# A change to a kernel

A Trainium2 kernel in raw Bass. Each change is traced through the code before it is run; then its result is given, and at the end why.

## The inputs

From the reference program:

~~~python
kernel_name = 'mk_adaln_ffn_d1_seqx_r2_bef02c'
_drawn_inputs = setup_inputs
def setup_inputs(seed: int=0):
    np.random.seed(seed)
    _w = jnp.asarray
    def _rec_inputs():
        import jax
        import jax.numpy as jnp
        _rk = jax.random.key(seed)
        x = -0.000125 + 0.9999 * jax.random.normal(jax.random.fold_in(_rk, 1), (8, 512, 2048), jnp.float32)
        _lenS = 512 - jax.random.randint(jax.random.fold_in(_rk, 7), (8,), 0, max(1, 512 // 4) + 1, jnp.int32)
        _lenS2 = 512 - jax.random.randint(jax.random.fold_in(_rk, 8), (8,), 0, max(1, 512 // 4) + 1, jnp.int32)
        itok_B_3_7 = jax.random.randint(jax.random.fold_in(_rk, 11), (8,), 3, 8, jnp.int32)
        return (x, itok_B_3_7)
    x, itok_B_3_7 = _rec_inputs()
    def _L0_cond_setup():
        import jax, jax.numpy as jnp
        import numpy as np
        RANK = 16
        ALPHA = 16.0
        SCALING = ALPHA / RANK
        N_ADAPTERS = 8
        IN_F = 2048
        OUT_F = 2048
        BATCH = 4
        SEQ = 1024
        key = jax.random.key(seed)
        kx, ka, kb, ki = jax.random.split(key, 4)
        x = jax.random.normal(kx, (BATCH, SEQ, IN_F), dtype=jnp.float32)
        A = jax.random.normal(ka, (N_ADAPTERS, OUT_F, RANK), dtype=jnp.float32) * 0.02
        B = jax.random.normal(kb, (N_ADAPTERS, RANK, IN_F), dtype=jnp.float32) * 0.02
        adapter_ids = jax.random.randint(ki, (BATCH,), 0, N_ADAPTERS, dtype=jnp.int32)
        return {'x': x, 'A': A, 'B': B, 'adapter_ids': adapter_ids}
    _L0_cond_all = _L0_cond_setup()
    _L0_cond_in = {k: v for k, v in _L0_cond_all.items() if k in ('A', 'B')}
    del _L0_cond_all
    def _L0_ffn_setup():
        import jax, jax.numpy as jnp
        import numpy as np
        TOP_K = 2
        SCALING = 32.0 / 64.0
        key = jax.random.key(seed)
        ks = jax.random.split(key, 6)
        Bsz, S, Din, Dout, R, E = (4, 1024, 2048, 2048, 64, 16)
        x = jax.random.normal(ks[0], (Bsz, S, Din), dtype=jnp.float32)
        base_w = jax.random.normal(ks[1], (Dout, Din), dtype=jnp.float32) * 0.02
        base_b = jax.random.normal(ks[2], (Dout,), dtype=jnp.float32) * 0.02
        A = jax.random.normal(ks[3], (R, Din), dtype=jnp.float32) * (1.0 / np.sqrt(Din))
        B = jax.random.normal(ks[4], (E, Dout, R), dtype=jnp.float32) * 0.02
        router_w = jax.random.normal(ks[5], (E, Din), dtype=jnp.float32) * 0.02
        return {'x': x, 'base_w': base_w, 'base_b': base_b, 'A': A, 'B': B, 'router_w': router_w}
    _L0_ffn_all = _L0_ffn_setup()
    _L0_ffn_in = {k: v for k, v in _L0_ffn_all.items() if k in ('base_w', 'base_b', 'A', 'B', 'router_w')}
    del _L0_ffn_all
    return {'x': x, 'itok_B_3_7': itok_B_3_7, 'L0_cond_A': _L0_cond_in['A'], 'L0_cond_B': _L0_cond_in['B'], 'L0_ffn_base_w': _L0_ffn_in['base_w'], 'L0_ffn_base_b': _L0_ffn_in['base_b'], 'L0_ffn_A': _L0_ffn_in['A'], 'L0_ffn_B': _L0_ffn_in['B'], 'L0_ffn_router_w': _L0_ffn_in['router_w']}
def setup_inputs(seed=0):
    import zlib
    import numpy as np
    out = dict(_drawn_inputs(seed))
    spreads = {}
    factors = {'L0_ffn_base_b': 2.768, 'L0_ffn_A': 8.0, 'L0_ffn_B': 8.0, 'L0_ffn_router_w': 8.0}
    for name, (base, spread) in spreads.items():
        noise = np.random.default_rng([zlib.crc32(name.encode()), seed]).standard_normal(out[name].shape)
        drawn = base * np.exp(spread * noise) if base else spread * noise
        out[name] = jnp.asarray(drawn.astype(out[name].dtype))
    for name, factor in factors.items():
        out[name] = (out[name] * factor).astype(out[name].dtype)
    return out
~~~

## The kernel

This version passes the check below. Parts that the changes do not touch are left out, as marked.

~~~python
from contextlib import ExitStack
import concourse.bass as bass
from concourse import mybir
F32 = mybir.dt.float32
F32R = mybir.dt.float32r
I32 = mybir.dt.int32
U32 = mybir.dt.uint32
ALU = mybir.AluOpType
ACT = mybir.ActivationFunctionType
AX = mybir.AxisListType
P = 128
BANK = 512
RING = 8
XRING = 8
def adaln_ffn(nc, x, itok, cond_A, cond_B, base_w, base_b, ffn_A, ffn_B, router_w, out):
    NB, T, D = x.shape
    NAD, _, RK = cond_A.shape
    E, O, R = ffn_B.shape
    NT = T // P
    NC = D // BANK
    KD = D // P
    KC = KD // NC
    OC = O // BANK
    EH = E // 2
    NP = E // 2
    MT = OC * NT
    assert T == BANK and NB * RK == P and NAD * RK == P and 2 * R == P and EH * RK == P and D == O
    W_GROUPS = O // (NT * P)
    PIECES = 2 * W_GROUPS
    NW = PIECES * KD
    TB_R, TB = 2 * RK, 3 * RK
    SQ = 32
    RS = (R + E + SQ - 1) // SQ
    NQ = P // SQ
    BK = 2 * RK
    ET = BANK // P
    EG = 4
    GROUPS = E // EG * OC
    PER_C = E // EG
    WB = 4
    WN = BANK // 2
# ... lines 42 to 50 left out
    with ExitStack() as ctx:
        def sb(name, shape, dt=F32):
            return ctx.enter_context(nc.sbuf_tensor(name, shape, dt))
        def sem(name):
            return ctx.enter_context(nc.semaphore(name))
        def f32(ap):
            return ap.bitcast(F32)
        g_dram = nc.dram_tensor("g_hilo", (2, P, O), F32, kind="Internal").ap()
# ... lines 59 to 62 left out
        with (nc.sbuf_tensor("early", [P, 2, RING, WN], F32) as early,
              nc.sbuf_tensor("early_u", [P, 2, 2, EG, ET * R], F32) as early_u):
# ... lines 65 to 71 left out
        xT = sb("xT", [P, XRING, T])
# ... lines 73 to 76 left out
        bxp = tmp[:, 0, :]
        bx = sb("bx", [P, T])
        ident = sb("ident", [P, P])
        spread = sb("spread", [P, 2, P], F32R)
# ... lines 81 to 87 left out
        ssum = sb("ssum", [P, NT])
        rs = sb("rs", [P, NT])
        top = sb("top", [P, NT, 8])
        xh = xT[:, :, :].rearrange("p a (h m) -> p (a h) m", h=2)
        sel = xT[:, 0, 0:NT * 2 * E].rearrange("p (t k e) -> p t k e", t=NT, k=2)
        comb = xT[:, 1, 0:NT * E].rearrange("p (t e) -> p t e", t=NT)
        wt2 = xT[:, 1, 128:128 + 2 * NT].rearrange("p (t k) -> p t k", t=NT)
        topf = xT[:, 1, 256:256 + 2 * NT].rearrange("p (t k) -> p t k", t=NT)
        topi = xT[:, 1, 384:384 + 8 * NT].bitcast(U32).rearrange("p (t k) -> p t k", t=NT)
        combk = xT[:, 2:4, :].rearrange("p a (t e k) -> p (a t) e k", e=E, k=RK)
        flat = bexpT[:, :, :, :].rearrange("p c a o -> p (c a o)")
        def carve(at, n):
            return flat[:, at:at + n]
        conda_q = carve(0, D).rearrange("p (n f) -> p n f", n=NAD)
# ... lines 102 to 111 left out
        BR = O // P
# ... lines 113 to 116 left out
        ps = ctx.enter_context(nc.psum_tensor("ps", [P, 8, BANK], F32))
        HB, ACC, MISC, BXB = 2, 4, 6, 7
# ... lines 119 to 135 left out
        s_xe, s_bxq = sem("x_transposed"), sem("bx_products")
        s_bxhi, s_bxlo = sem("bx_partial_hi"), sem("bx_partial_lo")
        s_bxp, s_lg, s_rep, s_bx = sem("bx_partial"), sem("logits"), sem("bx_spread"), sem("bx_copied")
        s_lm, s_exp, s_comb, s_ct = sem("logits_minus_max"), sem("exp"), sem("comb"), sem("comb_transposed")
# ... lines 140 to 145 left out
        DVE_PER_FRONT = 17
        def need(eng, s, v):
            if v > 0:
                eng.wait_ge(s, v)
        class Batch:
            def __init__(self, n):
                self.n, self.half, self.q = n, n // 2, n % 2
        def batches(step):
            for n in range(NB):
                step(Batch(n), Batch(n + 1) if n + 1 < NB else None)
        def is_last(f):
            return f.n + 1 >= NB
        X_AT = {82 + 3 * j // 2: j for j in range(KD)}
        BX_AFTER = {90: 4, 101: 8}
        SLOT_AT = {103: 8, 106: 9, 109: 10, 112: 11, 115: 12, 119: 13, 123: 14}
        SLOT_LAG = 4
        GA_AFTER, SEL_AFTER = 42, 62
        BT_AT, FA_AT, GA_AT, SEL_AT = 24, 36, 56, 72
        H_AFTER = 122
        E_AT = {30: 0, 50: 1, 62: 2, 74: 3, 82: 4, 88: 5, 92: 6, 99: 7, 107: 8, 116: 9}
        E_LATE = {0: 10, 1: 11, 2: 12, 3: 13, 5: 14, 6: 15}
        E_SLOT = (0, 1, 2, 4, 3, 0, 1, 2, 0, 1, 3, 4, 5, 6, 0, 1)
        E_LOAD_AT = {31: 3, 32: 4, 51: 5, 62: 6, 63: 7, 89: 8, 93: 9, 102: 10, 103: 11, 106: 12, 110: 13, 117: 14, 120: 15}
        PIECE_AT, X0_AT = {26: 5, 51: 6, 64: 7}, 32
        GLO_AT = 40
        XRES_AT, XQ_AT = {81: 0, 97: 1, 112: 2, 119: 3}, 108
        EB = 0
        WIDE_FROM = 2 * NT
        def e_bank(g):
            return EB if g >= len(E_AT) or g % 2 else HB
        def e_where(g):
            return g // PER_C, g % 2, g // 2 % 2
        def e_users(g):
            return [k for k in range(g) if E_SLOT[k] == E_SLOT[g]]
# ... lines 180 to 191 left out
        def load_small(eng, qs):
            for q in qs:
                eng.dma_start(ffna_q[q * SQ:(q + 1) * SQ, 0:R // SQ, :], ffna_v[q]).then_inc(s_small, 16)
                eng.dma_start(ffna_q[q * SQ:q * SQ + E, R // SQ, :], router_w[:, q * BANK:(q + 1) * BANK])\
                   .then_inc(s_small, 16)
        def load_cond_b(eng, qs):
            for q in qs:
                eng.dma_start(condb_q[q * SQ:(q + 1) * SQ], condb_v[q]).then_inc(s_condb, 16)
        T_FIRST = {m: (2 * m, 2 * m + 1) for m in range(8)}
        T_AHEAD = {12: (0,), 13: (1,), 14: (2,), 15: (3, 4)}
        T_AT = {0: (5, 6), 1: (7,), 4: (8, 9), 5: (10, 11), 6: (12, 13), 7: (14, 15)}
        REFILL_AT = {4: 0, 8: 1}
        def bx_before(m):
            return {4: range(0, KD), 8: range(KD, 2 * KD)}.get(m, ())
        def ring_place(f, j):
            return (j + KD // 2) % KD if f.n > 1 else j
        H_LO_AT = 1
        BXP_AT = 8
        SPREAD_AT, MAX_AT, EXP_AT, TOP_AT, COMB_AT, COMBK_AT = 9, 9, 9, 10, 11, 12
        REP_AT, CT_AT = 10, 13
        UP_AT = {13: 0, 14: 1}
        def load_xquad(eng, b, g, qs):
            for q in qs:
                eng.dma_start(xquad[q * SQ:(q + 1) * SQ, g], x_q[b, g, q]).then_inc(s_xquad[g], 16)
        def load_x0(eng, qs):
            for q in qs:
                eng.dma_start(xquad0[q * SQ:(q + 1) * SQ], x_0[q]).then_inc(s_x0[q // 2], 16)
        def load_w(eng, n, qs):
            need(eng, s_wt, (n - WB + 1) * KD)
            for q in qs:
                eng.dma_start(w_in[n % WB][q * SQ:(q + 1) * SQ], w_q[n, q]).then_inc(s_load[q // 2][n % WB], 16)
        def load_xres(eng, b, c):
            eng.dma_start(xres[:, :, c * BANK:(c + 1) * BANK],
                          x_v[b, :, :, c * BANK:(c + 1) * BANK]).then_inc(s_xres[c], 16)
        def load_first_xres(eng, k, h):
            eng.wait_ge(s_wt, (5 + k % 2) * KD)
            half = slice(h * (P // 2), (h + 1) * (P // 2))
            ts, cols = slice(k % 2 * 2, k % 2 * 2 + 2), slice(k // 2 * 2 * BANK, (k // 2 + 1) * 2 * BANK)
            eng.dma_start(xres[half, ts, cols], x_v[0, half, ts, cols]).then_inc(s_xres[k], 16)
        def xquad_free(eng, f, g):
            eng.wait_ge(s_xe, (2 * f.n + g + 1) * KD)
        def load_cond_a(eng, h):
            half = slice(h * (P // 2), (h + 1) * (P // 2))
            eng.dma_start(conda_q[half], condA_q[half]).then_inc(s_conda, 16)
        def tile_bank(n, m):
            return (ACC, ACC + 1)[m % 2] if n * MT + m < WIDE_FROM else (ACC, ACC + 1, EB, EB + 1)[m % 4]
        def adapter(eng, b):
            return eng.value_load(tok[0:1, b:b + 1], min_val=0, max_val=NAD - 1)
        block = ctx.enter_context(nc.Block())
        @block.sync
        def _(sp):
            def store_g(g):
                sp.wait_ge(s_glo, g + 1)
                sp.dma_start(g_dram[:, :, g * BANK:(g + 1) * BANK].rearrange("l p o -> p l o"),
                             g_out[g]).then_inc(s_gst[g], 16)
# ... lines 247 to 305 left out
            def step(b, f):
                for c in range(OC):
                    if f is None and c == OC - 1:
                        for t in range(NT):
                            sp.wait_ge(s_out, b.n * MT + NT * c + t + 1)
                            sp.dma_start(out_v[b.n, :, t, c * BANK:(c + 1) * BANK],
                                         xres[:, t, c * BANK:(c + 1) * BANK]).then_inc(s_store[c], 16)
                        continue
                    if f is not None and c < 2 and not is_last(f):
                        xquad_free(sp, f, c)
                        load_xquad(sp, f.n + 1, c, range(0, NQ // 2))
                    sp.wait_ge(s_out, b.n * MT + NT * (c + 1))
                    sp.dma_start(out_v[b.n, :, :, c * BANK:(c + 1) * BANK],
                                 xres[:, :, c * BANK:(c + 1) * BANK]).then_inc(s_store[c], 16)
                    if f is None:
                        continue
                    load_gm(f.n, c)
                    if c > 0:
                        reload(b, f, c - 1)
                if f is not None:
                    reload(b, f, OC - 1)
            def reload(b, f, c):
                sp.wait_ge(s_store[c], b.n * 16 + 16)
                load_xres(sp, f.n, c)
# ... lines 330 to 333 left out
        def _(pool):
            pool.memset(ffna_q[:, R // SQ, :], 0.0).then_inc(s_const, 1)
            pool.wait_ge(s_const, 1)
            pool.memset(ident[:, :], 0.0).then_inc(s_idn, 1)
            pool.wait_ge(s_idn, 1)
            pool.affine_select(out=ident[:, :], in_=ident[:, :], compare_op=ALU.not_equal, fill=1.0, base=0,
                               pattern=[[-1, P]], channel_multiplier=1).then_inc(s_idn, 1)
            fills = [(f32(gm_r[64:P, :]), 0.0), (table[:, :, :], 0.0), (f32(sbx_r[64:P, :, :]), 1.0)]
            pool.wait_ge(s_idn, 2)
            for n, (where, value) in enumerate(fills):
                pool.memset(where, value).then_inc(s_const, 1)
                pool.wait_ge(s_const, n + 2)
            pool.iota(iota_e[:, :], [[1, E]], base=0, channel_multiplier=0,
                      allow_small_or_imprecise_dtypes=True).then_inc(s_iota, 1)
            pool.wait_ge(s_iota, 1)
            pool.wait_ge(s_tok, 16)
            ids = [adapter(pool, b) for b in range(NB)]
            pool.wait_ge(s_bias, 16)
            pool.tensor_copy(bias_n[:, 1, :].bitcast(F32R), bias_n[:, 0, :]).then_inc(s_biashi, 1)
            pool.wait_ge(s_biashi, 1)
            pool.tensor_tensor(bias_n[:, 2, :].bitcast(F32R), bias_n[:, 0, :], bias_n[:, 1, :], ALU.subtract)\
                .then_inc(s_biaslo, 1)
            pool.wait_ge(s_bT, KC)
            pool.wait_ge(s_biaslo, 1)
            for b in range(NB):
                pool.tensor_copy(bT[:, :, b // 2, b % 2 * RK:(b % 2 + 1) * RK],
                                 bT_all[:, :, bass.ds(ids[b], 1), :].rearrange("p j n k -> p j (n k)"))\
                    .then_inc(s_bsel, 1)
            def front(f):
                pool.wait_ge(s_table, 4)
                need(pool, s_h, (f.n - 1) * 2 * OC)
                need(pool, s_lg, f.n - 1)
                pool.tensor_copy(cur[:, f.q, :], table[:, f.n, :]).then_inc(s_cur, 1)
                pool.wait_ge(s_cur, f.n + 1)
                pool.wait_ge(s_sbhi, f.n + 1)
                pool.tensor_tensor(sbx_r[32:64, f.q, :], bx[32:64, :], f32(sbx_r[32:64, f.q, :]), ALU.subtract)\
                    .then_inc(s_sblo, 1)
                pool.wait_ge(s_sblo, f.n + 1)
                if f.n == 0:
                    pool.wait_ge(s_ef, max(g for g in range(GROUPS) if E_SLOT[g] == 2) + 1)
                for h in range(2):
                    pool.wait_ge(s_uhi, f.n * 2 + h + 1)
                    pool.tensor_tensor(u_r[:, f.q, 1, h, :], tmp[:, h, :], f32(u_r[:, f.q, 0, h, :]),
                                       ALU.subtract).then_inc(s_ulo, 1)
            pool.wait_ge(s_biaslo, 1)
            front(Batch(0))
            def step(b, f):
                if f is not None:
                    front(f)
            batches(step)
        @block.scalar
        def _(act):
            def copy(dst, src):
                return act.activation(dst, src, ACT.Copy)
# ... lines 388 to 402 left out
            def copy_experts(g):
                act.wait_ge(s_ef, g + 1)
                for at, there, count in ((0, s_a, NB), (0, s_bT, KC), (1, s_fat, 2), (1, s_sm, 1),
                                         (2, s_xe, 2 * KD)):
                    if g == PER_C * at:
                        act.wait_ge(there, count)
                c, q, i = e_where(g)
                src = ps[:, e_bank(g):e_bank(g) + 2, :].rearrange("p b o -> p (b o)")\
                    .rearrange("p (a h m) -> p a m h", a=EG, h=2)
                dst = bexpT[q * R:(q + 1) * R, c, i * EG:(i + 1) * EG, :].rearrange("r a (m h l) -> r l a m h", h=2, l=2)
                for l in range(2):
                    ins = copy(dst[:, l], src[l * R:(l + 1) * R])
                ins.then_inc(s_ec, 1)
            def last_g_hi():
                g = W_GROUPS - 1
                act.wait_ge(s_wmm, NW)
                act.wait_ge(s_ulo, 2)
                copy(g_out[g][:, 0, :].bitcast(F32R), ps[:, ACC + g % 2, :]).then_inc(s_ghi, 1)
            def h_hi(b, c):
                for h in range(2):
                    act.wait_ge(s_h, (b.n * OC + c) * 2 + h + 1)
                    if h == 0:
                        need(act, s_acc, (b.n * OC + c - 1) * NT)
                    copy(h_r[:, c % 2, 0, h, :], ps[:, HB + h, :]).then_inc(s_hhi, 1)
            def slot(f, m, refill=True):
                if refill and m in REFILL_AT and not is_last(f):
                    xquad_free(act, f, REFILL_AT[m])
                    load_xquad(act, f.n + 1, REFILL_AT[m], range(NQ // 2, NQ))
                if m == BXP_AT:
                    act.wait_ge(s_bxq, (f.n + 1) * 2 * KD)
                    if f.n < 2:
                        act.wait_ge(s_gst[2 * f.n + 1], 16)
                    need(act, s_ulo, f.n * 2)
                    copy(bxp, ps[:, BXB, :]).then_inc(s_bxp, 1)
                    need(act, s_rep, f.n)
                    copy(bxs_r[:, 0, :], ps[:, BXB, :]).then_inc(s_bxhi, 1)
                if m == EXP_AT:
                    act.wait_ge(s_lm, f.n + 1)
                    act.activation(ex[:, :, :], ex[:, :, :], ACT.Exp).then_inc(s_exp, 1)
                if m == REP_AT:
                    act.wait_ge(s_rep, f.n + 1)
                    need(act, s_up, f.n * 2)
                    need(act, s_sblo, f.n)
                    copy(bx[:, :], ps[:, BXB, :]).then_inc(s_bx, 1)
                    act.wait_ge(s_bx, f.n + 1)
                    need(act, s_acc, (f.n - 1) * MT)
                    copy(sbx_r[0:64, f.q, :], bx[0:64, :]).then_inc(s_sbhi, 1)
                if m == COMBK_AT:
                    act.wait_ge(s_comb, f.n + 1)
                    for a in range(2):
                        copy(combk[:, 2 * a:2 * a + 2].rearrange("p t e k -> p (t e) k"),
                             comb[:, 2 * a:2 * a + 2].rearrange("p t e -> p (t e)").unsqueeze(2)
                             .to_broadcast([P, 2 * E, RK])).then_inc(s_combk, 1)
                if m in UP_AT:
                    h = UP_AT[m]
                    act.wait_ge(s_up, f.n * 2 + h + 1)
                    if f.n == 1:
                        act.wait_ge(s_ef, GROUPS)
                    copy(u_r[:, f.q, 0, h, :], tmp[:, h, :]).then_inc(s_uhi, 1)
            first = Batch(0)
            for n in range(NW):
# ... lines 464 to 474 left out
                if n in E_AT:
                    copy_experts(E_AT[n])
                if n in SLOT_AT:
                    if SLOT_AT[n] in UP_AT:
                        act.wait_ge(s_gst[2], 16)
                    slot(first, SLOT_AT[n], False)
            act.wait_ge(s_wmm, NW)
            h_hi(first, 0)
            last_g_hi()
            act.wait_ge(s_wt, NW)
            load_xquad(act, 1, 1, (2, 3))
            def step(b, f):
                for c in range(OC):
                    for t in range(NT):
                        if t == H_LO_AT:
                            if c < OC - 1:
                                h_hi(b, c + 1)
                            elif f is not None:
                                h_hi(f, 0)
                        if b.n == 0 and c * NT + t in E_LATE:
                            copy_experts(E_LATE[c * NT + t])
                        if f is not None:
                            slot(f, c * NT + t)
            batches(step)
        @block.vector
        def _(dve):
# ... lines 501 to 511 left out
            def take_a():
                dve.wait_ge(s_conda, 32)
                for b in range(NB):
                    dve.tensor_copy(a_t[:, :, b * RK:(b + 1) * RK],
                                    conda_q[:, bass.ds(ids[b], 1), :].rearrange("p n (r k) -> p (n r) k", k=RK))\
                       .then_inc(s_a, 1)
            def ffna_transposes():
                dve.wait_ge(s_small, 2 * NQ * 16)
                by_r = ffna_q.rearrange("p t (l r) -> p r t l", l=SQ)
                to_r = ffnaT.rearrange("p r (t l) -> p r t l", l=SQ)
                for h in range(2):
                    part = slice(h * KD // 2, (h + 1) * KD // 2)
                    dve.transpose(to_r[:, part], by_r[:, part]).then_inc(s_fat, 1)
# ... lines 525 to 534 left out
            def b_transposes():
                dve.wait_ge(s_condb, 16 * NQ)
                for i in range(KC):
                    dve.transpose(bT_all[:, 4 * i:4 * i + 4, :, :].rearrange("p j n k -> p j (n k)")
                                  .rearrange("p j (t l) -> p j t l", l=SQ),
                                  condb_q[:, :, i * P:(i + 1) * P].rearrange("p t (j l) -> p j t l", l=SQ))\
                       .then_inc(s_bT, 1)
# ... lines 542 to 557 left out
            def take_g(g):
                dve.wait_ge(s_wmm, (g + 1) * 2 * KD)
                if g >= 2:
                    dve.wait_ge(s_gst[g - 2], 16)
                dve.tensor_copy(g_out[g][:, 0, :].bitcast(F32R), ps[:, ACC + g % 2, :]).then_inc(s_ghi, 1)
                g_lo(g)
            def g_lo(g):
                dve.wait_ge(s_ghi, g + 1)
                dve.tensor_tensor(g_out[g][:, 1, :].bitcast(F32R), ps[:, ACC + g % 2, :], g_out[g][:, 0, :],
                                  ALU.subtract).then_inc(s_glo, 1)
            def h_lo(b, c):
                for h in range(2):
                    dve.wait_ge(s_hhi, (b.n * OC + c) * 2 + h + 1)
                    dve.tensor_tensor(h_r[:, c % 2, 1, h, :], ps[:, HB + h, :], f32(h_r[:, c % 2, 0, h, :]),
                                      ALU.subtract).then_inc(s_hlo, 1)
            def x_transpose(f, k):
                g, j = k // KD, k % KD
                place = ring_place(f, j)
                cols = slice(j * SQ, (j + 1) * SQ)
                if f.n == 0:
                    src = xquad0[:, g * KD // 2:(g + 1) * KD // 2, cols]
                    if k == 0:
                        for half in range(2):
                            dve.wait_ge(s_x0[half], NQ // 2 * 16)
                else:
                    src = xquad[:, g, :, cols]
                    if j == 0:
                        dve.wait_ge(s_xquad[g], f.n * NQ * 16)
                if g == 0 and place == 0:
                    need(dve, s_ct, f.n * 2)
                if f.n < 2 and g == 0 and j in (KD // 2, 3 * KD // 4):
                    dve.wait_ge(s_ef, [e for e in range(GROUPS) if E_SLOT[e] == j // 4 + 1][f.n] + 1)
                need(dve, s_bxq, f.n * 2 * KD + (0 if f.n == 2 and g == 0 else k - KD + 1))
                dve.transpose(xh[:, place, :].rearrange("p (t l) -> p t l", l=SQ), src).then_inc(s_xe, 1)
            def slot(f, m, x_too=True):
                base = f.n * DVE_PER_FRONT
                at = {MAX_AT: 0, TOP_AT: 1, COMB_AT: 10}.get(m, 0)
                count = [at]
                def link(ins):
                    count[0] += 1
                    return ins.then_inc(s_dve, 1)
                def after(n=None):
                    dve.wait_ge(s_dve, base + (count[0] if n is None else n))
                def wide(ap):
                    return ap.unsqueeze(2).to_broadcast([P, NT, E])
                for j in (T_FIRST if f.n == 1 else T_AT).get(m, ()) if x_too else ():
                    x_transpose(f, 2 * j)
                    x_transpose(f, 2 * j + 1)
                if m == MAX_AT:
                    dve.wait_ge(s_bxp, f.n + 1)
                    dve.wait_ge(s_bxhi, f.n + 1)
                    dve.tensor_tensor(bxs_r[:, 1, :], bxp, f32(bxs_r[:, 0, :]), ALU.subtract).then_inc(s_bxlo, 1)
                    dve.wait_ge(s_lg, f.n + 1)
                    lg = ps[:, MISC, 0:NT * E].rearrange("p (t e) -> p t e", t=NT)
                    link(dve.tensor_reduce(mx[:, :], lg, AX.X, ALU.max))
                    after()
                    dve.tensor_tensor(ex[:, :, :], lg, wide(mx[:, :]), ALU.subtract).then_inc(s_lm, 1)
                if m == TOP_AT:
                    dve.wait_ge(s_exp, f.n + 1)
                    link(dve.tensor_reduce(ssum[:, :], ex[:, :, :], AX.X, ALU.add))
                    after()
# ... lines 619 to 630 left out
                            link(ins)
                    link(dve.scalar_tensor_tensor(out=rs[:, :], in0=top[:, :, 0], scalar=1e-6, in1=top[:, :, 1],
                                                  op0=ALU.add, op1=ALU.add))
                if m == COMB_AT:
                    after()
                    link(dve.reciprocal(ssum[:, :], rs[:, :]))
                    link(dve.tensor_copy(topf[:, :, :], topi[:, :, 0:2]))
# ... lines 638 to 645 left out
                        link(dve.tensor_tensor(sel[:, :, k, :], sel[:, :, k, :], wide(wt2[:, :, k]), ALU.mult))
                    after()
                    dve.tensor_tensor(comb[:, :, :], sel[:, :, 0, :], sel[:, :, 1, :], ALU.add).then_inc(s_comb, 1)
                if m in UP_AT:
                    h = UP_AT[m]
                    dve.wait_ge(s_ct, f.n * 2 + h + 1)
                    dve.wait_ge(s_bx, f.n + 1)
                    need(dve, s_ulo, f.n * 2 - 2 + h + 1)
# ... lines 654 to 656 left out
            for n in range(NW):
# ... lines 658 to 674 left out
                if n >= GLO_AT and n % (2 * KD) == GLO_AT % (2 * KD):
                    take_g(n // (2 * KD) - 1)
                if n - SLOT_LAG in SLOT_AT:
                    slot(first, SLOT_AT[n - SLOT_LAG], False)
            h_lo(first, 0)
            g_lo(W_GROUPS - 1)
            def step(b, f):
                for c in range(OC):
                    for t in range(NT):
                        m = c * NT + t
                        if t == H_LO_AT:
                            if c < OC - 1:
                                h_lo(b, c + 1)
                            elif f is not None:
                                h_lo(f, 0)
                        if f is not None and m == MT - 1:
                            slot(f, m)
                        dve.wait_ge(s_acc, b.n * MT + m + 1)
                        if b.n == 0 and m % 2 == 0:
                            dve.wait_ge(s_xres[c // 2 * 2 + t // 2], 32)
                        elif t == 0:
                            dve.wait_ge(s_xres[c], b.n * 16 + 32)
                        xs = xres[:, t, c * BANK:(c + 1) * BANK]
                        dve.tensor_tensor(xs, ps[:, tile_bank(b.n, m), :], xs, ALU.add).then_inc(s_out, 1)
                        if f is not None and m < MT - 1:
                            slot(f, m)
                        if b.n + 2 < NB:
                            for j in T_AHEAD.get(m, ()):
                                x_transpose(Batch(b.n + 2), 2 * j)
                                x_transpose(Batch(b.n + 2), 2 * j + 1)
            batches(step)
        @block.tensor
        def _(pe):
            pe.wait_ge(s_idn, 2)
            def flip(bank, at, src, n=P):
                return pe.transpose(ps[:, bank, at:at + n], src, ident[0:n, 0:n])
            def w_product(n):
# ... lines 712 to 719 left out
            def expert_flips(g):
                pe.wait_ge(s_ein[E_SLOT[g]], 32 * (len(e_users(g)) + 1))
                need(pe, s_ec, g - 1 if g < len(E_AT) else g)
                for k in range(2 * EG):
                    ins = flip(e_bank(g) + k // 4, k % 4 * P, e_in[E_SLOT[g]][:, k // 2, k % 2 * P:(k % 2 + 1) * P])
                ins.then_inc(s_ef, 1)
            def ga_products():
                pe.wait_ge(s_fat, 2)
                for s in range(KD):
                    ins = pe.matmul(ps[0:R + E, MISC, 0:P], ffnaT[:, s, 0:R + E], a_t[:, s, :], start=(s == 0),
                                    stop=(s == KD - 1))
                ins.then_inc(s_sm, 1)
            def sel_products():
                pe.wait_ge(s_grs, 1)
                for b in range(NB):
                    ins = pe.matmul(ps[:, MISC, P + b * E:P + (b + 1) * E], grT[:, b].rearrange("e g k -> e (g k)"),
                                    ident[0:E, 0:E], start=True, stop=True)
                ins.then_inc(s_sel, 1)
            def h_products(b, c):
                pe.wait_ge(s_cur, b.n + 1)
                if b.n == 0:
                    pe.wait_ge(s_ec, max(PER_C * (c + 1), len(E_AT) - 1))
                for h in range(2):
                    need(pe, s_hlo, (b.n * OC + c - 1) * 2 + h + 1)
                    for j in range(4):
                        ins = pe.matmul(ps[32 * j:32 * j + 32, HB + h, :], cur[:, b.q, 0:2 * RK],
                                        bexpT[:, c, 4 * h + j, :], start=True, stop=True)
                    ins.then_inc(s_h, 1)
            def tile_products(b, c, t):
                m = c * NT + t
                acc = ps[:, tile_bank(b.n, m), :]
                if b.n == 0 and m == 0:
                    pe.wait_ge(s_biasrow, 32)
                if m == 0:
                    pe.wait_ge(s_ulo, b.n * 2 + 2)
                    pe.wait_ge(s_sblo, b.n + 1)
                if t == 0:
                    pe.wait_ge(s_gm[c], b.n * 64 + 64)
                    pe.wait_ge(s_hlo, (b.n * OC + c) * 2 + 2)
                if b.n == 0 and m == 1:
                    pe.wait_ge(s_glo, W_GROUPS)
                if b.n * MT + m < WIDE_FROM + 2:
                    need(pe, s_out, b.n * MT + m - 1)
                else:
                    pe.wait_ge(s_out, b.n * MT + m - 3)
                if b.n == 0 and m == WIDE_FROM + 2:
                    pe.wait_ge(s_ec, GROUPS)
                tok_t = slice(t * P, (t + 1) * P)
                for h in range(2):
                    hi, lo = h_r[:, c % 2, 0, h, :], h_r[:, c % 2, 1, h, :]
                    pe.matmul(acc, u_r[:, b.q, 0, h, tok_t], hi, start=(h == 0), stop=False)
                    pe.matmul(acc, u_r[:, b.q, 0, h, tok_t], lo, start=False, stop=False)
                    pe.matmul(acc, u_r[:, b.q, 1, h, tok_t], hi, start=False, stop=False)
                pe.matmul(acc, sbx_r[:, b.q, tok_t], gm_r[:, c * BANK:(c + 1) * BANK], start=False, stop=True)\
                  .then_inc(s_acc, 1)
            def bx_products(f, m):
                for k in bx_before(m):
                    g, j = k // KD, k % KD
                    if k == 0:
                        need(pe, s_up, f.n * 2)
                        pe.wait_ge(s_bsel, NB)
                    pe.wait_ge(s_xe, f.n * 2 * KD + k + 1)
                    at = j % NQ * SQ
                    pe.matmul(ps[at:at + BK, BXB, g * (T // 2):(g + 1) * (T // 2)], bT[:, j, f.half, :],
                              xh[:, ring_place(f, j), :], start=(j < NQ), stop=(j >= KD - NQ)).then_inc(s_bxq, 1)
            def slot(f, m):
                if m == SPREAD_AT:
                    pe.wait_ge(s_bxp, f.n + 1)
                    pe.wait_ge(s_cur, f.n + 1)
                    for t in range(NT):
                        ins = pe.matmul(ps[:, MISC, t * E:(t + 1) * E], bxp[:, t * P:(t + 1) * P],
                                        cur[:, f.q, TB_R:TB_R + E], start=True, stop=True)
                    ins.then_inc(s_lg, 1)
                if m == REP_AT:
                    pe.wait_ge(s_bxhi, f.n + 1)
                    pe.wait_ge(s_bxlo, f.n + 1)
                    pe.matmul(ps[:, BXB, :], spread[:, f.q, :], bxs_r[:, 0, :], start=True, stop=False)
                    pe.matmul(ps[:, BXB, :], spread[:, f.q, :], bxs_r[:, 1, :], start=False, stop=True)\
                      .then_inc(s_rep, 1)
                if m == CT_AT:
                    pe.wait_ge(s_combk, f.n * 2 + 2)
                    for h in range(2):
                        if h == 1:
                            pe.wait_ge(s_bx, f.n + 1)
                        for t in range(NT):
                            w = combk[:, t, h * EH:(h + 1) * EH, :].rearrange("p e k -> p (e k)")
                            ins = flip((MISC, BXB)[h], t * P, w)
                        ins.then_inc(s_ct, 1)
# ... lines 808 to 823 left out
            def step(b, f):
                for c in range(OC):
                    if c < OC - 1:
                        h_products(b, c + 1)
                    elif f is not None:
                        h_products(f, 0)
                    for t in range(NT):
                        if f is not None:
                            bx_products(f, c * NT + t)
                        tile_products(b, c, t)
                        if b.n == 0 and c * NT + t in E_LATE:
                            expert_flips(E_LATE[c * NT + t])
                        if f is not None:
                            slot(f, c * NT + t)
            batches(step)
_INS = ["x", "itok_B_3_7", "L0_cond_A", "L0_cond_B", "L0_ffn_base_w", "L0_ffn_base_b", "L0_ffn_A", "L0_ffn_B",
        "L0_ffn_router_w"]
def kernel(**inputs):
# ... lines 842 to 846 left out
    for name in _INS:
        a = np.ascontiguousarray(inputs[name])
        arrays[f"in_{name}"] = a
        args.append(nc.dram_tensor(f"in_{name}", a.shape, mybir.dt.from_np(a.dtype), kind="ExternalInput").ap())
    shape = inputs["x"].shape
    args.append(nc.dram_tensor("out_0", shape, F32, kind="ExternalOutput").ap())
# ... lines 853 to 856 left out
~~~

## The check

Each version is built for the chip and then run in the instruction-level simulator with its race detector on. The run must end, and the outputs must be finite and agree with the reference within bounds. A version can fail by a data race, a semaphore race, a deadlock, NaN or inf, wrong values, a read of memory that it has not written, or a refusal by the build. The simulator fills memory that was never written with NaN and refuses most reads of bytes that still belong to an earlier tile.

## Change 1, to the kernel above

~~~diff
--- before.py
+++ after.py
@@ -1,3 +1,4 @@
+from collections import namedtuple
 from contextlib import ExitStack
 import concourse.bass as bass
 from concourse import mybir
@@ -88,13 +89,14 @@
         ssum = sb("ssum", [P, NT])
         rs = sb("rs", [P, NT])
         top = sb("top", [P, NT, 8])
+        router = sb("router", [P, 4, T])
         xh = xT[:, :, :].rearrange("p a (h m) -> p (a h) m", h=2)
-        sel = xT[:, 0, 0:NT * 2 * E].rearrange("p (t k e) -> p t k e", t=NT, k=2)
-        comb = xT[:, 1, 0:NT * E].rearrange("p (t e) -> p t e", t=NT)
-        wt2 = xT[:, 1, 128:128 + 2 * NT].rearrange("p (t k) -> p t k", t=NT)
-        topf = xT[:, 1, 256:256 + 2 * NT].rearrange("p (t k) -> p t k", t=NT)
-        topi = xT[:, 1, 384:384 + 8 * NT].bitcast(U32).rearrange("p (t k) -> p t k", t=NT)
-        combk = xT[:, 2:4, :].rearrange("p a (t e k) -> p (a t) e k", e=E, k=RK)
+        sel = router[:, 0, 0:NT * 2 * E].rearrange("p (t k e) -> p t k e", t=NT, k=2)
+        comb = router[:, 1, 0:NT * E].rearrange("p (t e) -> p t e", t=NT)
+        wt2 = router[:, 1, 128:128 + 2 * NT].rearrange("p (t k) -> p t k", t=NT)
+        topf = router[:, 1, 256:256 + 2 * NT].rearrange("p (t k) -> p t k", t=NT)
+        topi = router[:, 1, 384:384 + 8 * NT].bitcast(U32).rearrange("p (t k) -> p t k", t=NT)
+        combk = router[:, 2:4, :].rearrange("p a (t e k) -> p (a t) e k", e=E, k=RK)
         flat = bexpT[:, :, :, :].rearrange("p c a o -> p (c a o)")
         def carve(at, n):
             return flat[:, at:at + n]
@@ -156,7 +158,7 @@
         def is_last(f):
             return f.n + 1 >= NB
         X_AT = {82 + 3 * j // 2: j for j in range(KD)}
-        BX_AFTER = {90: 4, 101: 8}
+        BX_AFTER = {90: (0, KD), 101: (KD, 2 * KD)}
         SLOT_AT = {103: 8, 106: 9, 109: 10, 112: 11, 115: 12, 119: 13, 123: 14}
         SLOT_LAG = 4
         GA_AFTER, SEL_AFTER = 42, 62
@@ -197,19 +199,44 @@
         def load_cond_b(eng, qs):
             for q in qs:
                 eng.dma_start(condb_q[q * SQ:(q + 1) * SQ], condb_v[q]).then_inc(s_condb, 16)
-        T_FIRST = {m: (2 * m, 2 * m + 1) for m in range(8)}
-        T_AHEAD = {12: (0,), 13: (1,), 14: (2,), 15: (3, 4)}
-        T_AT = {0: (5, 6), 1: (7,), 4: (8, 9), 5: (10, 11), 6: (12, 13), 7: (14, 15)}
-        REFILL_AT = {4: 0, 8: 1}
-        def bx_before(m):
-            return {4: range(0, KD), 8: range(KD, 2 * KD)}.get(m, ())
-        def ring_place(f, j):
-            return (j + KD // 2) % KD if f.n > 1 else j
+        LATE_AT = MT // 4
+        X_GROUPS = (11, 22)
+        def x_transposes(b, m):
+            if b == 0:
+                n, at = (1, 4 * m) if m < 8 else (2, 4 * (m - 10))
+                return [(n, at + i) for i in range(4) if 0 <= at < 2 * KD // n]
+            if b == 1 and m < 6:
+                return [(2, k) for k in range(KD + (0, 3, 6, 9, 12, 14)[m], KD + (3, 6, 9, 12, 14, 16)[m])]
+            if b == 1:
+                per, at = (2, 2 * (m - 6)) if m < 12 else (3, 12 + 3 * (m - 12))
+                return [(3, k) for k in range(at, at + per)]
+            if m < LATE_AT:
+                return [(b + 1, 2 * KD - 2 * LATE_AT + 2 * m + i) for i in range(2)]
+            return [(b + 2, 2 * (m - LATE_AT) + i) for i in range(2)]
+        def bx_groups(b, m):
+            a, e = X_GROUPS
+            if b == 0:
+                groups = {4: (1, (0, KD)), 8: (1, (KD, 2 * KD))}
+            elif b == 1:
+                groups = {0: (2, (0, KD)), 6: (2, (KD, 2 * KD)), 12: (3, (0, a))}
+            else:
+                groups = {0: (b + 1, (a, e)), 4: (b + 1, (e, 2 * KD)), 12: (b + 2, (0, a))}
+            return [groups[m]] if m in groups else []
+        def refills(b, m):
+            if b == 0:
+                return {4: [(2, 0)], 8: [(2, 1)]}.get(m, [])
+            if b == 1:
+                return {0: [(3, 0)], 8: [(3, 1)], 12: [(4, 0)]}.get(m, [])
+            return {4: [(b + 2, 1)], 12: [(b + 3, 0)]}.get(m, [])
+        def present(wanted):
+            return [p for p in wanted if p[0] < NB]
         H_LO_AT = 1
-        BXP_AT = 8
-        SPREAD_AT, MAX_AT, EXP_AT, TOP_AT, COMB_AT, COMBK_AT = 9, 9, 9, 10, 11, 12
-        REP_AT, CT_AT = 10, 13
-        UP_AT = {13: 0, 14: 1}
+        Steps = namedtuple("Steps", "bxp bx_lo logits peak exp spread top comb comb_k flips u")
+        FIRST_STEPS = Steps(8, 9, 9, 9, 9, 10, 10, 11, 12, 13, {13: (0,), 14: (1,)})
+        SECOND_STEPS = Steps(6, 6, 7, 7, 7, 7, 8, 9, 10, 11, {11: (0, 1)})
+        LATER_STEPS = Steps(4, 5, 7, 7, 7, 7, 8, 9, 10, 11, {11: (0, 1)})
+        def steps_of(f):
+            return (FIRST_STEPS, FIRST_STEPS, SECOND_STEPS, LATER_STEPS)[min(f.n, 3)]
         def load_xquad(eng, b, g, qs):
             for q in qs:
                 eng.dma_start(xquad[q * SQ:(q + 1) * SQ, g], x_q[b, g, q]).then_inc(s_xquad[g], 16)
@@ -228,8 +255,8 @@
             half = slice(h * (P // 2), (h + 1) * (P // 2))
             ts, cols = slice(k % 2 * 2, k % 2 * 2 + 2), slice(k // 2 * 2 * BANK, (k // 2 + 1) * 2 * BANK)
             eng.dma_start(xres[half, ts, cols], x_v[0, half, ts, cols]).then_inc(s_xres[k], 16)
-        def xquad_free(eng, f, g):
-            eng.wait_ge(s_xe, (2 * f.n + g + 1) * KD)
+        def xquad_free(eng, n, g):
+            eng.wait_ge(s_xe, (2 * n - 1 + g) * KD)
         def load_cond_a(eng, h):
             half = slice(h * (P // 2), (h + 1) * (P // 2))
             eng.dma_start(conda_q[half], condA_q[half]).then_inc(s_conda, 16)
@@ -311,9 +338,9 @@
                             sp.dma_start(out_v[b.n, :, t, c * BANK:(c + 1) * BANK],
                                          xres[:, t, c * BANK:(c + 1) * BANK]).then_inc(s_store[c], 16)
                         continue
-                    if f is not None and c < 2 and not is_last(f):
-                        xquad_free(sp, f, c)
-                        load_xquad(sp, f.n + 1, c, range(0, NQ // 2))
+                    for n, g in present(refills(b.n, c * NT)):
+                        xquad_free(sp, n, g)
+                        load_xquad(sp, n, g, range(0, NQ // 2))
                     sp.wait_ge(s_out, b.n * MT + NT * (c + 1))
                     sp.dma_start(out_v[b.n, :, :, c * BANK:(c + 1) * BANK],
                                  xres[:, :, c * BANK:(c + 1) * BANK]).then_inc(s_store[c], 16)
@@ -424,11 +451,9 @@
                     if h == 0:
                         need(act, s_acc, (b.n * OC + c - 1) * NT)
                     copy(h_r[:, c % 2, 0, h, :], ps[:, HB + h, :]).then_inc(s_hhi, 1)
-            def slot(f, m, refill=True):
-                if refill and m in REFILL_AT and not is_last(f):
-                    xquad_free(act, f, REFILL_AT[m])
-                    load_xquad(act, f.n + 1, REFILL_AT[m], range(NQ // 2, NQ))
-                if m == BXP_AT:
+            def slot(f, m):
+                at = steps_of(f)
+                if m == at.bxp:
                     act.wait_ge(s_bxq, (f.n + 1) * 2 * KD)
                     if f.n < 2:
                         act.wait_ge(s_gst[2 * f.n + 1], 16)
@@ -436,10 +461,10 @@
                     copy(bxp, ps[:, BXB, :]).then_inc(s_bxp, 1)
                     need(act, s_rep, f.n)
                     copy(bxs_r[:, 0, :], ps[:, BXB, :]).then_inc(s_bxhi, 1)
-                if m == EXP_AT:
+                if m == at.exp:
                     act.wait_ge(s_lm, f.n + 1)
                     act.activation(ex[:, :, :], ex[:, :, :], ACT.Exp).then_inc(s_exp, 1)
-                if m == REP_AT:
+                if m == at.spread:
                     act.wait_ge(s_rep, f.n + 1)
                     need(act, s_up, f.n * 2)
                     need(act, s_sblo, f.n)
@@ -447,14 +472,13 @@
                     act.wait_ge(s_bx, f.n + 1)
                     need(act, s_acc, (f.n - 1) * MT)
                     copy(sbx_r[0:64, f.q, :], bx[0:64, :]).then_inc(s_sbhi, 1)
-                if m == COMBK_AT:
+                if m == at.comb_k:
                     act.wait_ge(s_comb, f.n + 1)
                     for a in range(2):
                         copy(combk[:, 2 * a:2 * a + 2].rearrange("p t e k -> p (t e) k"),
                              comb[:, 2 * a:2 * a + 2].rearrange("p t e -> p (t e)").unsqueeze(2)
                              .to_broadcast([P, 2 * E, RK])).then_inc(s_combk, 1)
-                if m in UP_AT:
-                    h = UP_AT[m]
+                for h in at.u.get(m, ()):
                     act.wait_ge(s_up, f.n * 2 + h + 1)
                     if f.n == 1:
                         act.wait_ge(s_ef, GROUPS)
@@ -475,9 +499,9 @@
                 if n in E_AT:
                     copy_experts(E_AT[n])
                 if n in SLOT_AT:
-                    if SLOT_AT[n] in UP_AT:
+                    if SLOT_AT[n] in FIRST_STEPS.u:
                         act.wait_ge(s_gst[2], 16)
-                    slot(first, SLOT_AT[n], False)
+                    slot(first, SLOT_AT[n])
             act.wait_ge(s_wmm, NW)
             h_hi(first, 0)
             last_g_hi()
@@ -493,6 +517,9 @@
                                 h_hi(f, 0)
                         if b.n == 0 and c * NT + t in E_LATE:
                             copy_experts(E_LATE[c * NT + t])
+                        for n, g in present(refills(b.n, c * NT + t)):
+                            xquad_free(act, n, g)
+                            load_xquad(act, n, g, range(NQ // 2, NQ))
                         if f is not None:
                             slot(f, c * NT + t)
             batches(step)
@@ -572,7 +599,6 @@
                                       ALU.subtract).then_inc(s_hlo, 1)
             def x_transpose(f, k):
                 g, j = k // KD, k % KD
-                place = ring_place(f, j)
                 cols = slice(j * SQ, (j + 1) * SQ)
                 if f.n == 0:
                     src = xquad0[:, g * KD // 2:(g + 1) * KD // 2, cols]
@@ -583,16 +609,14 @@
                     src = xquad[:, g, :, cols]
                     if j == 0:
                         dve.wait_ge(s_xquad[g], f.n * NQ * 16)
-                if g == 0 and place == 0:
-                    need(dve, s_ct, f.n * 2)
                 if f.n < 2 and g == 0 and j in (KD // 2, 3 * KD // 4):
                     dve.wait_ge(s_ef, [e for e in range(GROUPS) if E_SLOT[e] == j // 4 + 1][f.n] + 1)
-                need(dve, s_bxq, f.n * 2 * KD + (0 if f.n == 2 and g == 0 else k - KD + 1))
-                dve.transpose(xh[:, place, :].rearrange("p (t l) -> p t l", l=SQ), src).then_inc(s_xe, 1)
-            def slot(f, m, x_too=True):
+                need(dve, s_bxq, f.n * 2 * KD + k - KD + 1)
+                dve.transpose(xh[:, j, :].rearrange("p (t l) -> p t l", l=SQ), src).then_inc(s_xe, 1)
+            def slot(f, m):
                 base = f.n * DVE_PER_FRONT
-                at = {MAX_AT: 0, TOP_AT: 1, COMB_AT: 10}.get(m, 0)
-                count = [at]
+                at = steps_of(f)
+                count = [{at.top: 1, at.comb: 10}.get(m, 0)]
                 def link(ins):
                     count[0] += 1
                     return ins.then_inc(s_dve, 1)
@@ -600,19 +624,17 @@
                     dve.wait_ge(s_dve, base + (count[0] if n is None else n))
                 def wide(ap):
                     return ap.unsqueeze(2).to_broadcast([P, NT, E])
-                for j in (T_FIRST if f.n == 1 else T_AT).get(m, ()) if x_too else ():
-                    x_transpose(f, 2 * j)
-                    x_transpose(f, 2 * j + 1)
-                if m == MAX_AT:
+                if m == at.bx_lo:
                     dve.wait_ge(s_bxp, f.n + 1)
                     dve.wait_ge(s_bxhi, f.n + 1)
                     dve.tensor_tensor(bxs_r[:, 1, :], bxp, f32(bxs_r[:, 0, :]), ALU.subtract).then_inc(s_bxlo, 1)
+                if m == at.peak:
                     dve.wait_ge(s_lg, f.n + 1)
                     lg = ps[:, MISC, 0:NT * E].rearrange("p (t e) -> p t e", t=NT)
                     link(dve.tensor_reduce(mx[:, :], lg, AX.X, ALU.max))
                     after()
                     dve.tensor_tensor(ex[:, :, :], lg, wide(mx[:, :]), ALU.subtract).then_inc(s_lm, 1)
-                if m == TOP_AT:
+                if m == at.top:
                     dve.wait_ge(s_exp, f.n + 1)
                     link(dve.tensor_reduce(ssum[:, :], ex[:, :, :], AX.X, ALU.add))
                     after()
@@ -631,7 +653,7 @@
                             link(ins)
                     link(dve.scalar_tensor_tensor(out=rs[:, :], in0=top[:, :, 0], scalar=1e-6, in1=top[:, :, 1],
                                                   op0=ALU.add, op1=ALU.add))
-                if m == COMB_AT:
+                if m == at.comb:
                     after()
                     link(dve.reciprocal(ssum[:, :], rs[:, :]))
                     link(dve.tensor_copy(topf[:, :, :], topi[:, :, 0:2]))
@@ -646,8 +668,7 @@
                         link(dve.tensor_tensor(sel[:, :, k, :], sel[:, :, k, :], wide(wt2[:, :, k]), ALU.mult))
                     after()
                     dve.tensor_tensor(comb[:, :, :], sel[:, :, 0, :], sel[:, :, 1, :], ALU.add).then_inc(s_comb, 1)
-                if m in UP_AT:
-                    h = UP_AT[m]
+                for h in at.u.get(m, ()):
                     dve.wait_ge(s_ct, f.n * 2 + h + 1)
                     dve.wait_ge(s_bx, f.n + 1)
                     need(dve, s_ulo, f.n * 2 - 2 + h + 1)
@@ -675,7 +696,7 @@
                 if n >= GLO_AT and n % (2 * KD) == GLO_AT % (2 * KD):
                     take_g(n // (2 * KD) - 1)
                 if n - SLOT_LAG in SLOT_AT:
-                    slot(first, SLOT_AT[n - SLOT_LAG], False)
+                    slot(first, SLOT_AT[n - SLOT_LAG])
             h_lo(first, 0)
             g_lo(W_GROUPS - 1)
             def step(b, f):
@@ -687,8 +708,6 @@
                                 h_lo(b, c + 1)
                             elif f is not None:
                                 h_lo(f, 0)
-                        if f is not None and m == MT - 1:
-                            slot(f, m)
                         dve.wait_ge(s_acc, b.n * MT + m + 1)
                         if b.n == 0 and m % 2 == 0:
                             dve.wait_ge(s_xres[c // 2 * 2 + t // 2], 32)
@@ -696,12 +715,10 @@
                             dve.wait_ge(s_xres[c], b.n * 16 + 32)
                         xs = xres[:, t, c * BANK:(c + 1) * BANK]
                         dve.tensor_tensor(xs, ps[:, tile_bank(b.n, m), :], xs, ALU.add).then_inc(s_out, 1)
-                        if f is not None and m < MT - 1:
+                        if f is not None:
                             slot(f, m)
-                        if b.n + 2 < NB:
-                            for j in T_AHEAD.get(m, ()):
-                                x_transpose(Batch(b.n + 2), 2 * j)
-                                x_transpose(Batch(b.n + 2), 2 * j + 1)
+                        for n, k in present(x_transposes(b.n, m)):
+                            x_transpose(Batch(n), k)
             batches(step)
         @block.tensor
         def _(pe):
@@ -772,8 +789,8 @@
                     pe.matmul(acc, u_r[:, b.q, 1, h, tok_t], hi, start=False, stop=False)
                 pe.matmul(acc, sbx_r[:, b.q, tok_t], gm_r[:, c * BANK:(c + 1) * BANK], start=False, stop=True)\
                   .then_inc(s_acc, 1)
-            def bx_products(f, m):
-                for k in bx_before(m):
+            def bx_products(f, span):
+                for k in range(*span):
                     g, j = k // KD, k % KD
                     if k == 0:
                         need(pe, s_up, f.n * 2)
@@ -781,22 +798,23 @@
                     pe.wait_ge(s_xe, f.n * 2 * KD + k + 1)
                     at = j % NQ * SQ
                     pe.matmul(ps[at:at + BK, BXB, g * (T // 2):(g + 1) * (T // 2)], bT[:, j, f.half, :],
-                              xh[:, ring_place(f, j), :], start=(j < NQ), stop=(j >= KD - NQ)).then_inc(s_bxq, 1)
+                              xh[:, j, :], start=(j < NQ), stop=(j >= KD - NQ)).then_inc(s_bxq, 1)
             def slot(f, m):
-                if m == SPREAD_AT:
+                at = steps_of(f)
+                if m == at.logits:
                     pe.wait_ge(s_bxp, f.n + 1)
                     pe.wait_ge(s_cur, f.n + 1)
                     for t in range(NT):
                         ins = pe.matmul(ps[:, MISC, t * E:(t + 1) * E], bxp[:, t * P:(t + 1) * P],
                                         cur[:, f.q, TB_R:TB_R + E], start=True, stop=True)
                     ins.then_inc(s_lg, 1)
-                if m == REP_AT:
+                if m == at.spread:
                     pe.wait_ge(s_bxhi, f.n + 1)
                     pe.wait_ge(s_bxlo, f.n + 1)
                     pe.matmul(ps[:, BXB, :], spread[:, f.q, :], bxs_r[:, 0, :], start=True, stop=False)
                     pe.matmul(ps[:, BXB, :], spread[:, f.q, :], bxs_r[:, 1, :], start=False, stop=True)\
                       .then_inc(s_rep, 1)
-                if m == CT_AT:
+                if m == at.flips:
                     pe.wait_ge(s_combk, f.n * 2 + 2)
                     for h in range(2):
                         if h == 1:
@@ -828,8 +846,8 @@
                     elif f is not None:
                         h_products(f, 0)
                     for t in range(NT):
-                        if f is not None:
-                            bx_products(f, c * NT + t)
+                        for n, span in present(bx_groups(b.n, c * NT + t)):
+                            bx_products(Batch(n), span)
                         tile_products(b, c, t)
                         if b.n == 0 and c * NT + t in E_LATE:
                             expert_flips(E_LATE[c * NT + t])
~~~

### Trace

1. The diff, hunk by hunk:
   - `namedtuple` is imported.
   - `router` [P, 4, T] F32 is added. `sel`, `comb`, `wt2`, `topf`, `topi`, `combk` move from `xT` to it.
   - `BX_AFTER` values become spans (k ranges).
   - `x_transposes`, `bx_groups`, `refills`, `Steps` replace the tables. `ring_place` goes.
   - `xquad_free` takes n and waits `s_xe` at `(2 * n - 1 + g) * KD`.
   - SP `step`: refills come from the table, at m = 4c.
   - ACT: `slot` loses its refill. `step` gains a refill after `h_hi` and before `slot`.
   - DVE: `x_transpose` loses its `s_ct` wait and writes `xh[:, j]`. `slot` loses transposes, and they now follow `slot`. The early `slot` at m = 15 goes.
   - PE: `bx_products` takes a span. `step` calls it for up to two batches ahead, on bank BXB.

2. Constants: NB = 8, T = 512, D = 2048, so NT = 4, OC = 4, KD = 16, MT = 16, NQ = 4, LATE_AT = 4. Every front has 2*KD = 32 transposes, each giving `s_xe` 1. Front 0 gives 32; `copy_experts` waits for `2 * KD`, which agrees.

3. `router` space: 4*512*4 = 8192 bytes per partition. Several allocations are left out, so the total cannot be formed, and nothing is concluded from it. Is each byte written before its first read? `topi`, `topf`, `wt2` and `sel` are partly in left-out lines of `slot`; their offsets inside the rows are those used before, and only the base differs. `comb` is written whole by the `tensor_tensor` with `s_comb`, and `combk` by two ACT copies before `pe.wait_ge(s_combk, f.n * 2 + 2)`.

4. Reuse of `router` across fronts, with the `s_ct` wait gone: could ACT overwrite `combk` while PE still flips it? ACT passed `act.wait_ge(s_up, f.n * 2 + h + 1)` in the previous front, and DVE raises `s_up` after `dve.wait_ge(s_ct, f.n * 2 + h + 1)` (the producing lines are left out, but the count follows those waits). The flips are therefore finished. DVE rewrites `comb` after the same `s_ct` waits, which imply that the ACT copies ended. No race is seen there.

5. Transpose order by hand.
   - b = 0, m = 0..7: (1, 0..31). m = 8, 9: `at` is negative, none. m = 10..13: (2, 0..15).
   - b = 1, m = 0..5: (2, 16..31). m = 6..11: (3, 0..11), two each. m = 12: (3, 12), (3, 13), (3, 14). m = 13: (3, 15..17). m = 14, 15: up to 23.
   - b = 2, m = 0..3: (3, 24..31). m = 4..15: (4, 0..23). Later batches do likewise.
   Every k appears once and in order, so the `s_xe` count maps to one (n, k).

6. Ring of 16 places: does k overwrite a place still being read? Transpose (n, k) waits `s_bxq` at 32n + k - 15, which is the product using the same place 16 transposes earlier. Products are also issued in order: b = 1 has (2, 0..15) at m = 0, (2, 16..31) at m = 6 and (3, 0..10) at m = 12; b = 2 has (3, 11..21) at m = 0 and (3, 22..31) at m = 4. For (3, 23) in b = 1 the wait is 104; products give 96 + 11 = 107. For (4, 23) the wait is 136 and products give 139. Both are met.

7. PE side: are the transposes ready without PE waiting on itself? (3, 0..10) at b = 1, m = 12 needs k = 10, made at m = 11. (3, 22..31) at b = 2, m = 4 needs k = 31, made after the output of m = 3. Neither needs the tile that follows it.

8. Bank BXB: does the early group for front 3 damage front 2's data? Flips of front 2 run at m = 11 and `need(pe, s_up, f.n * 2)` demands 6, so both halves of front 2 have been consumed. Within a group, `start=(j < NQ)` for g = 1 clears bits of the bank and quadrant, as the Trainium skill's PSUM page states, but the g = 0 sums are complete by then and data is not cleared. The split at 11 and 22 keeps the order, and no other BXB write falls between the parts.

9. Refill sources. `xquad_free(2, 0)` waits 48, reached at b = 0, m = 3, and is asked at m = 4. `(2, 1)` waits 64, reached at m = 7, asked at m = 8. `(3, 0)` waits 80, reached at b = 0, m = 13, asked at b = 1, m = 0. `(3, 1)` waits 96, reached at b = 1, m = 5, asked at m = 8. All are behind.

10. Now `(4, 0)`, asked at b = 1, m = 12: the wait is (2*4 - 1 + 0)*16 = 112. `s_xe` before b = 1, m = 6 is 96. Step 5 adds 12 over m = 6..11, giving 108, and three at m = 12, giving 111. The 112th is (3, 15), issued at m = 13. Can DVE reach that while ACT waits at m = 12?

11. ACT, b = 1, c = 3, t = 0: `for n, g in present(refills(b.n, c * NT + t))` yields (4, 0), since 4 < 8, and `xquad_free(act, n, g)` is an `act.wait_ge(s_xe, 112)` in ACT's own stream. Only after it does ACT reach t = 1, where `h_hi(f, 0)` with f.n = 2 raises `s_hhi` to 17 and 18. Earlier `h_hi` calls end with (1, 3), at `s_hhi` = 16.

12. DVE, b = 1, m = 13 (t = 1): `h_lo(f, 0)` comes first and does `dve.wait_ge(s_hhi, (2 * 4 + 0) * 2 + 0 + 1)` = 17. The transposes (3, 15..17) stand at the end of the same m, after the output add and `slot`. DVE therefore stays at `s_xe` = 111 until ACT gives 17, and ACT gives 17 only after 112. Does anything else raise `s_xe` or `s_hhi`? The printed increments are `x_transpose` on DVE and `h_hi` on ACT alone. The left-out prologue lines belong to front 0, whose 32 is fixed by step 2.

13. Is the cycle dependent on timing? Neither side has another path; both waits sit in program order of one engine. SP waits for the same 112 at c = 3 and merely joins. For b = 2 the equivalent wait is (5, 0): 144, with (4, 15) made at m = 11, so it is met at m = 12; the fault is peculiar to b = 1, where the pace differs by one transpose.

14. Remaining places: DVE counts `{at.top: 1, at.comb: 10}` match the former bases, and `peak` starts from 0. The ACT write of `bxp` in front 2 at m = 6 is held by `need(act, s_ulo, 4)`. The prologue's use of `BX_AFTER` is left out.

15. Weighing: no earlier race was found in the printed lines, while steps 10 to 12 give a closed wait between ACT and DVE on every schedule, in batch 1. The unseen space total could come sooner. The forecast is that the run stops with ACT at `s_xe` >= 112 and DVE at `s_hhi` >= 17.

Verdict before the run: it deadlocks (chance of passing: 3 in 100).

### Result

The version deadlocked.

~~~text
DeadlockException: Deadlock detected!
simulate(): machine quiescent with 45 timeline(s) still parked — deadlock:
  core 0 I-2074: parked on SemWait { wait: SyncWait { sync_type: semaphore, id: 181, ant_name: Some("h_hi"), wait_mode: sem_ge_imm, wait_value: Some(17), wait_reg: None }, receive_overhead_ns: 7 }
  core 0 I-226: parked on SemWait { wait: SyncWait { sync_type: semaphore, id: 162, ant_name: Some("x_transposed"), wait_mode: sem_ge_imm, wait_value: Some(112), wait_reg: None }, receive_overhead_ns: 0 }
  core 0 I-4030: parked on SemWait { wait: SyncWait { sync_type: semaphore, id: 182, ant_name: Some("h_lo"), wait_mode: sem_ge_imm, wait_value: Some(17), wait_reg: None }, receive_overhead_ns: 29 }
[cut]
~~~

## Trying a fix

Steps 10 to 12 found it. ACT is parked on "x_transposed" >= 112 for refill (4, 0), and "h_hi" >= 17 is the `h_lo(f, 0)` wait that holds DVE before (3, 15). "h_lo" >= 17 likely is PE at batch 2; the message is cut. Transpose (3, 15) must come at m = 12.

~~~diff
--- before.py
+++ after.py
@@ -209,6 +209,6 @@
                 return [(2, k) for k in range(KD + (0, 3, 6, 9, 12, 14)[m], KD + (3, 6, 9, 12, 14, 16)[m])]
             if b == 1:
-                per, at = (2, 2 * (m - 6)) if m < 12 else (3, 12 + 3 * (m - 12))
-                return [(3, k) for k in range(at, at + per)]
+                cuts = (0, 2, 4, 6, 8, 10, 12, 16, 19, 22, 24)
+                return [(3, k) for k in range(cuts[m - 6], cuts[m - 5])]
             if m < LATE_AT:
                 return [(b + 1, 2 * KD - 2 * LATE_AT + 2 * m + i) for i in range(2)]
~~~

Four transposes now follow the output of m = 12, so `s_xe` reaches 112 with no need of `s_hhi` 17. Transpose (3, 15) waits `s_bxq` 96, long reached. Steps 13 to 15 take 16..18, 19..21 and 22, 23, so batch 2 still starts at 24, and (3, 16) stays at m = 13. No space or count changes. The later refills were recounted and are met; a race over left-out aliases remains the risk. Chance of passing: 87 in 100.

The patched version passed the check.

The run confirms that an `s_xe` of 112 within DVE's m = 12 ends the cycle; the patched version was not run on a chip. The patch cures the fault and adds no wait. It gives up the even 3-per-step pacing: m = 12 now takes four transposes and m = 15 two. Asking for `(4, 0)` at b = 2, m = 0 would, by the count, be another place. The pass does not prove each other hunk alone.

## Why change 1 failed

The deciding rule comes from the code: a wait placed in an engine's stream must not need work that depends on a later item of that stream.

Before the change, `REFILL_AT = {4: 0, 8: 1}` protected these lines. `T_FIRST` and `T_AT` finished a front's 16 and 32 transposes by m = 3 and m = 7 at the latest, before ACT asked for each refill. A chip would hang too, since the semaphore waits are unsatisfiable.

The trace in hindsight. The forecast was right. Steps 10 to 12 decided it, and they hold. The count for (5, 0) in step 13 holds, but its closing reason, that the pace differs by one transpose, is not exact. By the end of m = 11, batch 1 has made 12 transposes of front 3, while batch 2 has made 16 of front 4. One is only what batch 1 still lacks after m = 12, where it has made 15 of the 16.

Step 4 rested on left-out lines for the `s_up` increment, and step 3 on left-out parts of `slot` and an unformed space total. The build reached simulation, so the space doubt is settled. The patched version keeps `router`, the dropped `s_ct` wait and the BXB grouping, so its pass supports steps 4, 6 and 8 in the simulator.

To carry over. When a prefetch wait is moved to another slot of a software pipeline, count the semaphore increments the producing engine can reach by that slot, including any wait of that producer on something the waiting engine issues later; count the transitional batches separately from the steady ones.
